# A change to a kernel

A Trainium2 kernel in raw Bass. Each change is traced through the code before it is run; then its result is given, and at the end why.

## The inputs

From the reference program:

~~~python
kernel_name = 'mk_macaron_d1_jaxref_r8_23a6ed'
~~~

The reference program's inputs, by name, type and shape:

~~~text
L0_attn_x: float32 [8, 1024, 128]
L0_attn_ln_scale: float32 [128]
L0_attn_ln_bias: float32 [128]
L0_attn_W_hidden: float32 [128, 512]
L0_attn_b_hidden: float32 [512]
L0_attn_W_qk: float32 [128, 128]
L0_attn_b_qk: float32 [128]
L0_attn_os_weight: float32 [2, 128]
L0_attn_os_bias: float32 [2, 128]
L0_attn_W_out: float32 [256, 128]
L0_attn_b_out: float32 [128]
L0_ffn_gate_w: float32 [8, 128]
L0_ffn_gate_b: float32 [8]
L0_ffn_w1: float32 [8, 128, 176]
L0_ffn_b1: float32 [8, 176]
L0_ffn_w3: float32 [8, 128, 176]
L0_ffn_b3: float32 [8, 176]
L0_ffn_w2: float32 [8, 176, 128]
L0_ffn_b2: float32 [8, 128]
L0_ffn_sw1: float32 [128, 176]
L0_ffn_sb1: float32 [176]
L0_ffn_sw3: float32 [128, 176]
L0_ffn_sb3: float32 [176]
L0_ffn_sw2: float32 [176, 128]
L0_ffn_sb2: float32 [128]
~~~

## The kernel

This version passes the check below. Parts that the changes do not touch are left out, as marked.

~~~python
from contextlib import ExitStack
import numpy as np
import concourse.bass as bass
from concourse import mybir
F32 = mybir.dt.float32
F32R = mybir.dt.float32r
I32 = mybir.dt.int32
ALU = mybir.AluOpType
ACT = mybir.ActivationFunctionType
AX = mybir.AxisListType
B, N, D = 8, 1024, 128
E, H, HID = 8, 176, 256
P = 128
KT = N // P
HALF = N // 2
# ... lines 16 to 18 left out
W_UL, W_A, W_B, EW = UP, 2 * UP, 2 * UP + D, 2 * UP + 3 * D
# ... lines 20 to 22 left out
BROWS = H - P
WS = 2 * HID + D + 2 * D
O_QK, O_OUT = 2 * HID, 2 * HID + D
C_LNS, C_LNB, C_BQK, C_BG, C_QW, C_KW, C_QB, C_KB, C_HB, C_GB = 0, 1, 2, 3, 5, 6, 7, 8, 9, 10
# ... lines 27 to 42 stand in the diff
        self.first_tile = first_tile
        self.first_of_next = f * B + batches[-1] + 1
def make_groups():
    out, k = [], 0
    for f in range(2):
        tile = 0
        for batches in GROUPS[f]:
            out.append(Group(k, f, batches, tile))
            tile += out[-1].n_tiles
            k += 1
# ... lines 53 to 61 stand in the diff
         act_b=14, order=14, rank=15, down=15, select=16, residual=16, prefix=17, place=18,
# ... lines 63 to 69 stand in the diff
           qk=-6, silu_qk=-5, make_q0=-4, v0=-4, make_k0=-3, silu_v0=-3, make_k1=-1, v1=-1, silu_v1=0, make_q1=1,
# ... lines 71 to 75 left out
EXP_START = 50
WEIGHTS = dict(last_a=0, high_a=1, low_a=3, last_e=6, high_e=8, high_down=10, low_e=12, high_s=14, low_s=22)
# ... lines 78 to 84 stand in the diff
            slots.append([])
        slots[k].append(stage)
    def prep(k, i):
# ... lines 88 to 91 left out
        if i % B == g.batches[-1]:
            for s in range(2):
                at(k + steps["place"] + TABLE[i // B] + s, "table", g, s)
    def comb(k, i):
# ... lines 96 to 101 stand in the diff
    for name, k in WEIGHTS.items():
        at(k, "weights", name)
# ... lines 104 to 106 left out
    first, second = [g for g in GS if g.f == 0]
    for n, b in enumerate(first.batches):
        comb(EXP_START + first.n_tiles + EXP_LAG + 1 + 9 * n, b)
    base = EXP_START + len(TILES[0]) + 8
# ... lines 111 to 119 left out
    for b in range(B):
        prep(base + b * ATT_PERIOD + PREP_START, B + b)
# ... lines 122 to 134 stand in the diff
                weights(*a)
            elif stage == "prep":
                prep(*a)
            elif stage == "table":
                table(*a)
            elif stage == "exp":
# ... lines 141 to 146 stand in the diff
                score(*a)
            elif stage in ("value", "value_first") and value:
                value(*a)
EARLY = ("times_g0", "times_g1", "residual0", "residual1", "residual", "times_a", "shift", "place")
LATE = ("times_b",)
def vector_order(stage):
    if stage[0] == "exp":
        return 0
# ... lines 155 to 161 stand in the diff
    def __init__(self, tensor, full, free):
        self.t, self.full, self.free, self.fills, self.uses = tensor, full, free, 0, 0
# ... lines 164 to 167 left out
        self.t, self.full, self.free, self.filled, self.freed = bank.t, bank.full, bank.free, bank.fills, bank.uses
class Tick:
    def __init__(self, sem):
        self.sem, self.n = sem, 0
    def up(self):
        self.n += 1
        return self.sem, 1
COMB = {}
for slot in SLOTS:
# ... lines 177 to 182 stand in the diff
        def sb(name, shape, dt=F32):
            words = 1
            for s in shape[1:]:
                words *= s
            t = nc.alloc_sbuf_tensor_at(name, shape, dt, offset=top[0])
            top[0] += -(-words * 4 // 64) * 64
            return t
        def sem(name):
            return ctx.enter_context(nc.semaphore(name))
        def ps(name, shape):
            return ctx.enter_context(nc.psum_tensor(name, shape, F32))
        rp = [Bank(ps(f"rp{k}", [P, N])[:, 0:N], sem(f"rp_full{k}"), sem(f"rp_free{k}")) for k in range(2)]
        accs = ps("accs", [P, N])
        acc = [Bank(accs[:, k * HALF:(k + 1) * HALF], sem(f"acc_full{k}"), sem(f"acc_free{k}")) for k in range(2)]
# ... lines 197 to 204 stand in the diff
        top[0] = here
# ... lines 206 to 213 left out
        const = sb("const", [P, NCONST])
        tri, ones = sb("tri", [P, P], F32R), sb("ones", [P, P], F32R)
        zero = sb("zero", [P, ST])
        ident, margin = const[:, K_ID:K_ID + P], const[:, K_MARGIN:K_MARGIN + E * E]
        erow = const[:, K_E:K_E + E]
        st = [sb(f"st{k}", [P, KT, 6]) for k in range(2)]
        mv = [sb(f"mv{k}", [P, KT, 2]) for k in range(4)]
# ... lines 221 to 228 stand in the diff
        mx, sm, rc = sb("mx", [P, KT]), sb("sm", [P, KT]), sb("rc", [P, KT])
        mp = sb("mp", [P, 2, KT * E])
        sel = sb("sel", [P, KT * E], F32R)
        upto = sb("upto", [P, KT * E], F32R)
# ... lines 233 to 239 stand in the diff
        ev, lv = sb("ev", [1, NTMAX]), sb("lv", [1, NTMAX])
        tab = [sb(f"tab{g.k}", [1, 2 * NTMAX + E], I32) for g in GS]
# ... lines 242 to 245 left out
        ms = sb("ms", [P, 2, GMAX * KT * E])
# ... lines 247 to 253 stand in the diff
        here = top[0]
        es_h = [sb(f"es_h{k}", [P, ST], F32R) for k in range(2)]
        es_l = [sb(f"es_l{k}", [P, ST], F32R) for k in range(2)]
        yo = [sb(f"yo{k}", [P, 2, D]) for k in range(4)]
        after = top[0]
        top[0] = here
        ua = [sb(f"ua{k}", [P, N]) for k in range(2)]
        assert top[0] >= after
        over = top[0]
# ... lines 263 to 269 left out
        (axf, ax_l), (kf, k_l), (qf, q_l) = (split(k, N) for k in ("ax_l", "k_l", "q_l"))
        vf = sb("vf", [P, KT * HID])
# ... lines 272 to 277 stand in the diff
        wsf, bvf = sb("wsf", [P, WS]), sb("bvf", [1, HID])
        warm = sb("warm", [P, 1])
        assert max(top[0], end) <= nc.sbuf_usable_end, (top[0], end, nc.sbuf_usable_end)
        x_loaded = [sem(f"x_loaded{b}") for b in range(B)]
        consts_loaded, cols_loaded, wa_loaded, we_loaded, w2_loaded, ws_loaded = (
            sem(k) for k in ("consts_loaded", "cols_loaded", "wa_loaded", "we_loaded", "w2_loaded", "ws_loaded"))
        bv_loaded = sem("bv_loaded")
        spare_done, zero_done, scattered = sem("spare_done"), sem("zero_done"), [sem(f"scattered{k}") for k in range(3)]
# ... lines 286 to 291 stand in the diff
            sem(k) for k in ("wa_ready", "we_ready", "w2_ready", "ws_ready", "bv_ready"))
        norm, route, xsum, tabs = Tick(sem("norm")), Tick(sem("route")), Tick(sem("xsum")), Tick(sem("tabs"))
        xn_done, xna_done, xh_done, lg_done, sl_done = (sem(k) for k in ("xn_done", "xna_done", "xh_done", "lg_done", "sl_done"))
        upto_done = sem("upto_done")
        sel_done, carry_done, idx_done, tab_done, row_done = (
            sem(k) for k in ("sel_done", "carry_done", "idx_done", "tab_done", "row_done"))
# ... lines 298 to 300 left out
        comb_done, bias_done = sem("comb_done"), sem("bias_done")
        axh_done, axl_done, kqf_done, kqh_done, kql_done = (
            sem(k) for k in ("axh_done", "axl_done", "kqf_done", "kqh_done", "kql_done"))
        a_done, av_done = sem("a_done"), sem("av_done")
        use = {}
        def c(k):
            return col[:, k:k + 1]
        def half(t, h):
            return t[:, h * HALF:(h + 1) * HALF]
        def tile(t, k):
            return t[:, k * P:(k + 1) * P]
        def xtile(b, t):
            return X[:, b * N + t * P:b * N + (t + 1) * P]
        def columns(at, width):
            return wb[:, 0:E * EW].rearrange("p (e w) -> p e w", w=EW)[:, :, at:at + width]
        def pair(t, at, width):
# ... lines 317 to 331 stand in the diff
            return 256 * len([j for j in range(i) if xn_no(j) == k])
        block = ctx.enter_context(nc.Block())
        @block.tensor
        def _(pe):
# ... lines 336 to 348 left out
            def take_turn(k):
                turn_next[k] += 1
                return take(turns[k][turn_next[k] % len(turns[k])])
            def product(o, ah, al, bh, bl, start=True, stop=True):
# ... lines 353 to 361 stand in the diff
                pass
            def prep(i, name):
                b, f = i % B, i // B
                mine, big = 2 * f, (None, 1)[f]
                if name in ("turn0", "turn1"):
                    h = int(name[-1])
# ... lines 368 to 374 stand in the diff
                    for h in range(2):
                        u = use["xt", i, h]
                        pe.wait_ge(u.free, u.freed)
# ... lines 378 to 422 left out
            def exp(f, s):
                tiles = TILES[f]
                turned, up = s < len(tiles), 0 <= s - 2 < len(tiles)
                if turned or up:
# ... lines 427 to 429 left out
                    if up:
                        n = BASE[f] + s - 2
                        if s - 2 < 2:
                            pe.wait_ge(use["ex", n].free, use["ex", n].freed)
                        else:
                            pe.wait_ge(esl_done, n + 1 - 2 * (f + 1))
                        if tiles[s - 2][1] == 0:
                            pe.wait_ge(tab_done, tiles[s - 2][0].k + 1)
                            pe.wait_ge(we_ready, 1)
# ... lines 439 to 448 stand in the diff
                        use["up", n] = u
# ... lines 450 to 462 left out
                if 0 <= s - 7 < len(tiles):
# ... lines 464 to 468 left out
                    pe.wait_ge(before.free, before.freed)
                    u = use["y", n] = take_turn(f)
                    for k in range(2):
                        mm(tile(u.t, k), tile(ht[n % 2], k), wd[:, bass.ds(w + W_A, D)], start=True, stop=False)
                        last = mm(tile(u.t, k), tile(ht[n % 2], 2), wd[:, bass.ds(w + W_B + k * D, D)],
# ... lines 474 to 479 stand in the diff
                    pe.wait_ge(kql_done, 4 * b + 2 + m // 2)
# ... lines 481 to 485 left out
            def value(b, m, s):
# ... lines 487 to 504 left out
            def att(b, name):
# ... lines 506 to 536 left out
                elif name in ("project0", "project1"):
# ... lines 538 to 541 left out
                    for t in range(4):
# ... lines 543 to 549 stand in the diff
            act.wait_ge(init_done, 1)
            act_fn(warm[:], zero[:, 0:1], ACT.Silu)
            def weights(name):
# ... lines 553 to 560 left out
                elif name == "high_down":
                    act.wait_ge(w2_loaded, 16)
                    down = wd[:, 0:E * EW].rearrange("p (e w) -> p e w", w=EW)
# ... lines 564 to 614 left out
            def exp(f, s):
# ... lines 616 to 641 left out
                if 0 <= s - 4 < len(tiles):
# ... lines 643 to 650 left out
                    whole, rest = hs[n % 2][:, 0:2 * P], hs[n % 2][:, 2 * P:3 * P]
                    act_fn(two(whole), u3[n % 3][:, :, 0:P], ACT.Silu)
# ... lines 653 to 658 stand in the diff
                    u = use["ax", b, h]
# ... lines 660 to 663 left out
                    act_fn(half(axf, h), u.t, ACT.Identity, bias=c(C_LNB), scale=c(C_LNS)).then_inc(u.free, 1)
# ... lines 665 to 685 left out
            def score(b, m):
# ... lines 687 to 689 left out
                if n == 0:
                    for k in range(4):
                        act.wait_ge(stored[k], 16 * len(range(k, BASE[1], 4)))
                if n >= 2:
                    act.wait_ge(av_done, n - 1)
# ... lines 695 to 701 stand in the diff
            x_at, norm_at = {}, {}
# ... lines 703 to 718 left out
            def rstd(key, one, two, steps):
# ... lines 720 to 736 left out
                    last.then_inc(*norm.up())
# ... lines 738 to 748 stand in the diff
                if name == "last_a":
                    dve.wait_ge(wa_loaded, 32)
                    v.tensor_tensor(ra[:], ra[:], la[:], ALU.subtract).then_inc(moved, 1)
                    dve.wait_ge(consts_loaded, 16)
# ... lines 753 to 777 left out
            def wide(t):
# ... lines 779 to 784 stand in the diff
                rk = te(rank[:, at * KT * E:(at + 1) * KT * E])
# ... lines 786 to 793 left out
                elif name in ("norm0", "norm1"):
                    h = int(name[-1])
                    k = xn_no(i)
                    if h == 0:
                        if scattered_by(i, k):
# ... lines 799 to 805 stand in the diff
                    dve.wait_ge(xh_done, 2 * i + h + 1)
                    v.tensor_tensor(half(xt_l, h), u.t, half(xt_h, h).bitcast(F32), ALU.subtract).then_inc(u.free, 1)
                elif name == "shift":
# ... lines 809 to 811 left out
                    v.tensor_reduce(dn[:], both, AX.X, ALU.add).then_inc(u.free, 1)
# ... lines 813 to 856 left out
                elif name == "place":
# ... lines 858 to 861 left out
                    v.scalar_tensor_tensor(posf[:], erow.unsqueeze(1).to_broadcast([P, KT, E]), float(g.stride),
                                           te(u.t[:, 0:KT * E]), ALU.mult, ALU.add).then_inc(u.free, 1)
# ... lines 864 to 868 left out
                    else:
# ... lines 870 to 875 stand in the diff
                    dve.wait_ge(route.sem, route.n)
                    if g.k >= 2 and b == g.batches[0]:
                        for k in range(3):
                            dve.wait_ge(scattered[k], scattered_by(GS[g.k - 2].first_of_next, k))
# ... lines 880 to 887 stand in the diff
                    dve.wait_ge(route.sem, route.n)
                    v.tensor_reduce(w12[i][:], mp[:].rearrange("p j (t e) -> p (j t) e", e=E), AX.X, ALU.add)\
                        .then_inc(*route.up())
                elif name == "times_a":
                    u, third = use["first_a", i], use["third_a", i]
                    dve.wait_ge(third.free, third.freed)
# ... lines 894 to 905 left out
            def table(g, k):
# ... lines 907 to 937 left out
                v.tensor_scalar(lv[:], lv[:], float(ST), None, ALU.mult).then_inc(*tabs.up())
                dve.wait_ge(tabs.sem, tabs.n)
                v.scalar_tensor_tensor(t[:, 0:n], ev[:], float(g.stride), lv[:], ALU.mult, ALU.add)
# ... lines 941 to 946 stand in the diff
                dve.wait_ge(tabs.sem, tabs.n)
                v.scalar_tensor_tensor(sh[:], sh[:], float(ST), eo[:], ALU.mult, ALU.subtract).then_inc(*tabs.up())
# ... lines 949 to 963 left out
            def exp(f, s):
                tiles = TILES[f]
                x_tile, up = 0 <= s - 1 < len(tiles), 0 <= s - 3 < len(tiles)
                if x_tile:
# ... lines 968 to 970 left out
                    if up:
                        dve.wait_ge(u3_done, BASE[f] + s - 2)
                    last = v.tensor_tensor(two(es_l[n % 2]), pair(u.t, UP, P), two(es_h[n % 2]).bitcast(F32), ALU.subtract)
                    if up:
# ... lines 975 to 980 stand in the diff
                    dve.wait_ge(u3_done, n + 1)
                    if x_tile:
                        dve.wait_ge(esl_done, BASE[f] + s - 2 * (f + 1))
                    v.tensor_tensor(u3[n % 3][:], pair(u.t, 0, H), u3[n % 3][:], ALU.mult).then_inc(u.free, 1)
                if 0 <= s - 8 < len(tiles):
# ... lines 986 to 994 stand in the diff
                b, at = i % B, 4 * COMB[i] + s
                dve.wait_ge(gathered[at % 4], 64 * (at // 4 + 1))
                dve.wait_ge(*x_at[b])
                for j in range(2):
                    for q in range(2):
                        t = 2 * s + q
                        last = v.scalar_tensor_tensor(xtile(b, t), yg[:, at % 4, q, j, :], w12[i][:, j * KT + t:j * KT + t + 1],
                                                      xtile(b, t), ALU.mult, ALU.add)
                    if j == 0:
                        last.then_inc(*xsum.up())
# ... lines 1005 to 1010 stand in the diff
# ... lines 1011 to 1056 left out
                elif name in ("residual0", "residual1"):
# ... lines 1058 to 1061 left out
                    part = X[:, b * N + h * HALF:b * N + (h + 1) * HALF]
                    v.tensor_tensor(part, u.t, part, ALU.add).then_inc(u.free, 1)
                    x_at[b] = (u.free, u.freed)
                elif name == "add_bias":
# ... lines 1066 to 1072 stand in the diff
            gp.memset(zero[:], 0.0).then_inc(init_done, 1)
            for k in range(3):
                gp.memset(xn[k][:], 1.0)
            for k in range(2):
                rest = two(hs[k][:, 2 * P:3 * P])
                gp.memset(rest[:, :, BROWS + 1:64], 0.0)
                last = gp.memset(rest[:, :, BROWS:BROWS + 1], 1.0)
# ... lines 1080 to 1097 stand in the diff
                    return
                g = group_of(i)
                at = 4 * COMB[i] + s
                if s == 0:
                    pool.wait_ge(row_done, g.k + 1)
                    done = BASE[g.f] + g.first_tile + g.n_tiles
                    for k in range(4):
                        pool.wait_ge(stored[k], 16 * len(range(k, done, 4)))
                if at >= 4:
                    pool.wait_ge(comb_done, at - 3)
                for q in range(2):
                    for j in range(2):
                        place = bass.IndirectOffsetOnAxis(ap=row[g.k][:, g.batches.index(i % B), j, 2 * s + q:2 * s + q + 1], axis=0)
                        gp.indirect_dma_start(out=yg[:, at % 4, q, j, :], out_offset=None, in_=ys[g.k], in_offset=place)\
# ... lines 1112 to 1118 stand in the diff
                sp.dma_start(X[:, b * N:(b + 1) * N], x_batch(x, b)).then_inc(x_loaded[b], 16)
            load_x(0)
            sp.dma_start(ra[:], raw_a).then_inc(wa_loaded, 16)
            sp.dma_start(la[:], last_a).then_inc(wa_loaded, 16)
            sp.dma_start(const[:], consts).then_inc(consts_loaded, 16)
            sp.dma_start(col[:], cols).then_inc(cols_loaded, 16)
            load_x(1)
            sp.dma_start(re[:], raw_e).then_inc(we_loaded, 16)
            sp.dma_start(le[:], last_e).then_inc(we_loaded, 16)
            sp.dma_start(r2[:], raw2).then_inc(w2_loaded, 16)
            sp.dma_start(wsf[:], wsmall).then_inc(ws_loaded, 16)
            sp.dma_start(bvf[:], bv_in).then_inc(bv_loaded, 16)
# ... lines 1131 to 1139 stand in the diff
                pass
            def table(g, k):
                if k == 0:
                    return
                sp.wait_ge(tab_done, g.k + 1)
# ... lines 1145 to 1151 stand in the diff
                if j == 0:
                    for k in range(3):
                        sp.wait_ge(scattered[k], scattered_by(g.f * B + g.batches[-1] + 1, k))
                    sp.wait_ge(zero_done, 16 * E * (g.k + 1))
                    sp.wait_ge(spare_done, 16 * len(GS))
# ... lines 1157 to 1170 stand in the diff
                    sp.wait_ge(u.free, u.freed)
# ... lines 1172 to 1184 stand in the diff
           L0_ffn_gate_b, L0_ffn_w1, L0_ffn_b1, L0_ffn_w3, L0_ffn_b3, L0_ffn_w2, L0_ffn_b2, L0_ffn_sw1,
# ... lines 1186 to 1188 left out
    def arr(a):
        return np.ascontiguousarray(a, np.float32)
    def zeros(*shape):
        return np.zeros(shape, np.float32)
    def with_bias(w, b):
        rows = np.concatenate([w[:D - 1], b.reshape(1, -1)])
        last = np.concatenate([np.repeat(w[D - 1:], D - 1, axis=0), zeros(1, w.shape[1])])
# ... lines 1196 to 1201 left out
    raw_a, last_a = with_bias(np.concatenate([s1, s3, arr(L0_ffn_gate_w).T, ends], axis=1),
                              np.concatenate([c1, c3, zeros(E), ends_b]))
    raw_e, last_e = with_bias(np.concatenate([a for e in range(E) for a in (w1[e], w3[e])], axis=1),
                              np.concatenate([a for e in range(E) for a in (b1[e], b3[e])]))
    downs, biases = list(w2) + [s2], list(b2) + [c2]
    rest = [np.concatenate([w[P:], b.reshape(1, D), zeros(64 - BROWS - 1, D)] * 2) for w, b in zip(downs, biases)]
    raw2 = np.concatenate([w[:P] for w in downs] + rest, axis=1)
    osw, osb, bh = arr(L0_attn_os_weight), arr(L0_attn_os_bias), arr(L0_attn_b_hidden)
    one = zeros(P)
    one[BROWS] = 1.0
    one_cols = [L0_attn_ln_scale, L0_attn_ln_bias, L0_attn_b_qk, bh[HID:HID + P], bh[HID + P:],
                osw[0], osw[1], osb[0], osb[1], one]
# ... lines 1214 to 1224 stand in the diff
        "x": arr(L0_attn_x), "cols": arr(cols), "consts": arr(consts), "raw_a": raw_a, "last_a": last_a,
        "raw_e": raw_e, "last_e": last_e, "raw2": arr(raw2), "wsmall": arr(wsmall), "bv_in": bh[:HID].reshape(1, HID),
    }
    nc = bacc.Bacc("TRN2", target_bir_lowering=False, num_devices=1)
    args = [nc.dram_tensor(k, a.shape, mybir.dt.from_np(a.dtype), kind="ExternalInput").ap()
            for k, a in arrays.items()]
    out = nc.dram_tensor("out", (B, N, D), F32, kind="ExternalOutput").ap()
    build(nc, *args, out)
    got = run_bass_kernel_spmd(nc, [arrays], core_ids=[0])
    return got.results[0]["out"]
~~~

## The check

Each version is built for the chip and then run in the instruction-level simulator with its race detector on. The run must end, and the outputs must be finite and agree with the reference within bounds. A version can fail by a data race, a semaphore race, a deadlock, NaN or inf, wrong values, a read of memory that it has not written, or a refusal by the build. The simulator fills memory that was never written with NaN and refuses most reads of bytes that still belong to an earlier tile.

## Change 1, to the kernel above

~~~diff
--- before.py
+++ after.py
@@ -27,16 +27,20 @@
 C_BOR = C_GB + E
 NCOL = C_BOR + D
 ST = 256
-GROUPS = [[[0, 1, 2, 3], [4, 5, 6, 7]], [[0, 1, 2, 3], [4, 5, 6, 7]]]
+GROUPS = [[[0, 1, 2, 3], [4, 5, 6, 7]], [[0, 1, 2, 3, 4], [5, 6, 7]]]
 NTMAX = 48
 K_ID, K_MARGIN, K_TRI, K_ONES, K_E, K_J = 0, P, P + E * E, 2 * P + E * E, 3 * P + E * E, 3 * P + E * E + E
 K_STEP = K_J + NTMAX
-NCONST = K_STEP + KT * E
+K_TOKEN = K_STEP + KT * E
+K_ZERO = K_TOKEN + KT
+XW = D + 2
+NCONST = K_ZERO + 2 * XW
 class Group:
     def __init__(self, k, f, batches, first_tile):
         self.k, self.f, self.batches = k, f, batches
         self.cap = len(batches) * N
         self.stride = self.cap + ST
+        self.width = XW if f else D
         self.n_tiles = 2 * self.cap // ST + E - 1
         self.spare = E * self.stride
         self.rows = self.spare + (E - 1) * ST
@@ -53,9 +57,11 @@
     return out
 GS = make_groups()
 GMAX = max(len(g.batches) for g in GS)
+TRASH = 2 * GMAX * N
 TILES = [[(g, j) for g in GS if g.f == f for j in range(g.n_tiles)] for f in range(2)]
 BASE = [0, len(TILES[0])]
 EXP_LAG = 10
+SENT_RING, INFO_RING, SUM_RING = 8, 16, 12
 PREP = [
     dict(stats0=0, stats1=1, rstd=2, root=3, norm0=6, norm1=7, turn0=7, split0=8, turn1=8, split1=9, logits=10, third_a=10,
          third=11, shift=11, first_a=11, silu=12, times_a=12, rest=12, third_b=13, act_a=13, softmax=13, times_b=13,
@@ -63,7 +69,7 @@
          weights=19),
     dict(stats0=0, stats1=1, rstd=2, root=3, norm0=4, norm1=5, turn0=6, split0=7, turn1=8, split1=9, logits=10,
          third_a=11, shift=11, silu=12, third=12, first_a=13, softmax=13, times_a=14, order=14, rank=15, act_a=15,
-         select=16, rest=16, third_b=17, times_b=17, prefix=17, act_b=18, place=18, down=19, residual=20, weights=20),
+         select=16, rest=16, third_b=17, times_b=17, prefix=17, act_b=18, weights=17, place=18, down=19, residual=20, second=23),
 ]
 TABLE = [1, 6]
 ATT = dict(stats=-21, rstd=-18, norm0=-13, norm1=-12, turn0=-11, scale0=-10, split0=-9, turn1=-9, scale1=-8, split1=-7,
@@ -78,7 +84,7 @@
 def group_of(i):
     return next(g for g in GS if g.f == i // B and i % B in g.batches)
 def schedule():
-    rank = ["exp", "score", "value", "att", "weights", "prep", "table", "value_first", "comb"]
+    rank = ["exp", "score", "value", "att", "weights", "prep", "table", "value_first", "comb", "sum"]
     slots = []
     def at(k, *stage):
         while len(slots) <= k:
@@ -96,6 +102,13 @@
         for s in range(4):
             at(k + 2 * s, "comb", i, "collect", s)
             at(k + 2 * s + 3, "comb", i, "add", s)
+    def sums(k, g, lag):
+        n = 0
+        for b in g.batches:
+            for s in range(4):
+                at(k + n, "sum", B + b, "load", s)
+                at(k + n + lag, "sum", B + b, "add", s)
+                n += 1
     def experts(k, f):
         for s in range(len(TILES[f]) + EXP_LAG):
             at(k + s, "exp", f, s)
@@ -122,13 +135,11 @@
     base += 8 * ATT_PERIOD
     experts(base, 1)
     first, second = [g for g in GS if g.f == 1]
-    for n, b in enumerate(first.batches):
-        comb(base + first.n_tiles + EXP_LAG + 1 + 9 * n, B + b)
-    for n, b in enumerate(second.batches):
-        comb(base + len(TILES[1]) + EXP_LAG + 8 * n, B + b)
+    sums(base + first.n_tiles + EXP_LAG + 8, first, 3)
+    sums(base + len(TILES[1]) + EXP_LAG + 8, second, SUM_RING)
     return [sorted(slot, key=lambda stage: rank.index(stage[0])) for slot in slots]
 SLOTS = schedule()
-def run(weights, prep, table, exp, comb, att, score=None, value=None, order=None):
+def run(weights, prep, table, exp, comb, sums, att, score=None, value=None, order=None):
     for slot in SLOTS:
         for stage, *a in sorted(slot, key=order) if order else slot:
             if stage == "weights":
@@ -141,6 +152,8 @@
                 exp(*a)
             elif stage == "comb":
                 comb(*a)
+            elif stage == "sum":
+                sums(*a)
             elif stage == "att":
                 att(*a)
             elif stage == "score" and score:
@@ -155,7 +168,7 @@
     name = stage[2] if stage[0] in ("att", "prep") else ""
     if name in EARLY:
         return 1
-    return 3 if name in LATE or stage[0] == "prep" and name in ("split0", "split1") else 4 if stage[0] == "comb" else 2
+    return 3 if name in LATE or stage[0] == "prep" and name in ("split0", "split1") else 4 if stage[0] in ("comb", "sum") else 2
 def scalar_order(stage):
     return stage[0] == "score"
 class Bank:
@@ -177,6 +190,7 @@
     for stage in slot:
         if stage[0] == "comb" and stage[2:] == ("collect", 0):
             COMB[stage[1]] = len(COMB)
+SUMS = {B + b: n for n, b in enumerate(b for g in GS if g.f for b in g.batches)}
 def build(nc, x, cols, consts, raw_a, last_a, raw_e, last_e, raw2, wsmall, bv_in, out):
     with ExitStack() as ctx:
         top = [-(-nc.sbuf_base // 64) * 64]
@@ -197,8 +211,8 @@
         m0 = Bank(ps("m0", [P, HALF])[:, 0:HALF], sem("m0_full"), sem("m0_free"))
         m1 = Bank(ps("m1", [P, HALF])[:, 0:HALF], sem("m1_full"), sem("m1_free"))
         turns = [[m0, m1, acc[0], acc[1]], [m0, acc[0], acc[1]], [m1]]
-        xs = [nc.dram_tensor(f"xs{g.k}", (g.rows, D), F32).ap() for g in GS]
-        ys = [nc.dram_tensor(f"ys{g.k}", (g.n_tiles * ST, D), F32).ap() for g in GS]
+        xs = [nc.dram_tensor(f"xs{g.k}", (g.rows, g.width), F32).ap() for g in GS]
+        ys = [nc.dram_tensor(f"ys{g.k}", (TRASH + ST if g.f else g.n_tiles * ST, D), F32).ap() for g in GS]
         X = sb("X", [P, B * N])
         here = top[0]
         wd = sb("wd", [P, NB])
@@ -221,8 +235,8 @@
         ri = [sb(f"ri{k}", [P, KT], I32) for k in range(4)]
         vv = [sb(f"vv{k}", [P, KT]) for k in range(4)]
         t1, t2 = sb("t1", [P, KT]), sb("t2", [P, KT])
-        xn = [sb(f"xn{k}", [P, N]) for k in range(3)]
-        xna = xn[2]
+        xn = [sb(f"xn{k}", [P, KT * XW]) for k in range(3)]
+        xna = xn[2][:, 0:N]
         xt_h, xt_l = sb("xt_h", [P, N], F32R), sb("xt_l", [P, N], F32R)
         lg, sl, dn, ex, sc, bi, posf = (sb(k, [P, KT, E]) for k in ("lg", "sl", "dn", "ex", "sc", "bi", "posf"))
         rank = sb("rank", [P, GMAX * KT * E])
@@ -233,7 +247,7 @@
         carry = sb("carry", [P, E], F32R)
         w12 = [sb(f"w12_{i}", [P, 2 * KT]) for i in range(2 * B)]
         idx = [sb(f"idx{k}", [P, GMAX, 2, KT], I32) for k in range(2)]
-        row = [sb(f"row{g.k}", [P, GMAX, 2, KT], I32) for g in GS]
+        row = [sb(f"row{g.k}", [P, GMAX, 2, KT], I32) for g in GS if g.f == 0]
         cnt, tf, cum, sh, eo = (sb(k, [P, E]) for k in ("cnt", "tf", "cum", "sh", "eo"))
         ti = sb("ti", [P, E], I32)
         shift = sb("shift", [P, 2 * GMAX * KT])
@@ -247,7 +261,9 @@
         top[0] = here
         yg = sb("yg", [P, 4, 2, 2, D])
         assert 2 * NTMAX * E + 2 * GMAX * KT * E <= 16 * D
-        xld = [sb(f"xld{k}", [P, ST]) for k in range(4)]
+        xld = [sb(f"xld{k}", [P, 2 * XW]) for k in range(4)]
+        ids = [sb(f"ids{k}", [P, 2], I32) for k in range(INFO_RING)]
+        factor = [sb(f"factor{k}", [P, 2]) for k in range(INFO_RING)]
         u3 = [sb(f"u3_{k}", [P, 2, H]) for k in range(3)]
         hs = [sb(f"hs{k}", [P, 3 * P]) for k in range(2)]
         ht = [sb(f"ht{k}", [P, 3 * P]) for k in range(2)]
@@ -272,6 +288,9 @@
         gate = [sb(f"gate{k}", [P, N]) for k in range(2)]
         end = top[0]
         top[0] = over
+        yz = sb("yz", [P, SUM_RING * 4 * D])
+        assert SUM_RING * 4 * D <= 6 * N and SENT_RING * ST <= KT * HID
+        top[0] = over
         ra, la = sb("ra", [P, NA]), sb("la", [P, NA])
         re, le = sb("re", [P, E * UP]), sb("le", [P, E * UP])
         r2 = sb("r2", [P, 2 * (E + 1) * D])
@@ -286,6 +305,9 @@
         loaded = [sem(f"loaded{k}") for k in range(4)]
         stored = [sem(f"stored{k}") for k in range(4)]
         gathered = [sem(f"gathered{k}") for k in range(4)]
+        sent = [sem(f"sent{k}") for k in range(SENT_RING)]
+        collected = [sem(f"collected{k}") for k in range(SUM_RING)]
+        info_done, second_done, sum_done = sem("info_done"), sem("second_done"), sem("sum_done")
         out_stored = sem("out_stored")
         init_done, cast_done, moved, w_hi = sem("init_done"), sem("cast_done"), sem("moved"), sem("w_hi")
         wa_ready, we_ready, w2_ready, ws_ready, bv_ready = (
@@ -317,15 +339,21 @@
             return t[:].rearrange("p (k w) -> p k w", k=2)[:, :, at:at + width]
         def two(t):
             return t[:].rearrange("p (k w) -> p k w", k=2)
+        def leaving(m):
+            return vf[:, m % SENT_RING * ST:(m % SENT_RING + 1) * ST]
         def downs(k, first, n):
             at = (k * (E + 1) + first) * D
             return r2[:, at:at + n * D].rearrange("p (e w) -> p e w", w=D)
+        def empty(g):
+            return const[:, K_ZERO:K_ZERO + 2 * XW] if g.f else zero[:]
         def slot_rows(t, at):
             return t[bass.ds(at, ST), :].rearrange("(p k) d -> p (k d)", p=P)
         def x_batch(t, b):
             return t[b].rearrange("(p t) d -> p (t d)", p=P)
         def by_tile(t):
             return t[:].rearrange("p (e t) -> p t e", e=E)
+        def xn_tile(i, t, width):
+            return xn[xn_no(i)][:, t * XW:t * XW + width]
         def xn_no(i):
             return i % 3 if i < B else i % 2
         def scattered_by(i, k):
@@ -353,9 +381,9 @@
                 mm(o, ah, bh, start=start, stop=False)
                 mm(o, al, bh, start=False, stop=False)
                 return mm(o, ah, bl, start=False, stop=stop)
-            def turn(u, src, n):
+            def turn(u, src, n, stride=P):
                 for k in range(n):
-                    last = nc.tensor.transpose(tile(u.t, k), tile(src, k), ident)
+                    last = nc.tensor.transpose(tile(u.t, k), src[:, k * stride:k * stride + P], ident)
                 last.then_inc(u.full, 1)
                 return u
             def weights(name):
@@ -368,7 +396,7 @@
                     if i == 0 and h == 0:
                         pe.wait_ge(consts_loaded, 16)
                     pe.wait_ge(xn_done, 2 * i + h + 1)
-                    use["xt", i, h] = turn(take_turn(mine), half(xn[xn_no(i)], h), 4)
+                    use["xt", i, h] = turn(take_turn(mine), xn[xn_no(i)][:, 4 * h * XW:], 4, XW)
                 elif name == "logits":
                     if i == 0:
                         pe.wait_ge(wa_ready, 1)
@@ -439,10 +467,11 @@
                     u = take_rp()
                     if turned:
                         n = BASE[f] + s
+                        width = tiles[s][0].width
                         use["ex", n] = u
                         for k in range(2):
                             at = k * HALF + UP
-                            last = nc.tensor.transpose(u.t[:, at:at + P], tile(xld[n % 4], k), ident)
+                            last = nc.tensor.transpose(u.t[:, at:at + P], xld[n % 4][:, k * width:k * width + P], ident)
                     if up:
                         n = BASE[f] + s - 2
                         g, j = tiles[s - 2]
@@ -474,6 +503,8 @@
                                   start=False, stop=True)
                     last.then_inc(u.full, 1)
             def comb(i, what, s):
+                pass
+            def sums(i, what, s):
                 pass
             def score(b, m):
                 if m in (0, 2, 4):
@@ -543,7 +574,7 @@
                         for k in range(2):
                             last = mm(tile(u.t, t), tile(half(gate[h], k), t), tile(wo, k), start=(k == 0), stop=(k == 1))
                     last.then_inc(u.full, 1)
-            run(weights, prep, table, exp, comb, att, score, value)
+            run(weights, prep, table, exp, comb, sums, att, score, value)
         @block.scalar
         def _(act):
             act_fn = nc.scalar.activation
@@ -653,6 +684,8 @@
                     act_fn(two(rest)[:, :, 0:BROWS], u3[n % 3][:, :, P:H], ACT.Silu).then_inc(hs_done, 1)
             def comb(i, what, s):
                 pass
+            def sums(i, what, s):
+                pass
             def att(b, name):
                 if name in ("scale0", "scale1"):
                     h = int(name[-1])
@@ -695,7 +728,7 @@
                 act_fn(ua[m % 2][:], u.t[:], ACT.Relu, scale=1.0 / N).then_inc(u.free, 1)
                 act.wait_ge(u.free, u.freed)
                 act_fn(ua[m % 2][:], ua[m % 2][:], ACT.Square).then_inc(a_done, 1)
-            run(weights, prep, table, exp, comb, att, score, order=scalar_order)
+            run(weights, prep, table, exp, comb, sums, att, score, order=scalar_order)
         @block.vector
         def _(dve):
             v = nc.vector
@@ -738,11 +771,11 @@
                 norm_at[key] = norm.n
             def low(o, a, high):
                 return v.tensor_tensor(o, a, high.bitcast(F32), ALU.subtract)
-            def normed(b, key, dst, width, h):
+            def normed(b, key, dst, width, h, stride=P):
                 m, r = mv[mv_of[key] % 4], ri[mv_of[key] % 4]
                 dve.wait_ge(norm.sem, norm_at[key])
                 for t in range(4 * h, 4 * h + 4):
-                    last = v.tensor_scalar(tile(dst, t)[:, 0:width], xtile(b, t)[:, 0:width], m[:, t, 0:1],
+                    last = v.tensor_scalar(dst[:, t * stride:t * stride + width], xtile(b, t)[:, 0:width], m[:, t, 0:1],
                                            r[:, t:t + 1].bitcast(F32), ALU.subtract, ALU.mult)
                 return last
             def weights(name):
@@ -779,6 +812,11 @@
                 return t[:].unsqueeze(2).to_broadcast([P, KT, E])
             def te(t):
                 return t.rearrange("p (t e) -> p t e", e=E)
+            def mark(i, j):
+                at = group_of(i).batches.index(i % B)
+                beside = xn[xn_no(i)][:].rearrange("p (t w) -> p t w", w=XW)
+                v.tensor_copy(beside[:, :, D + 1], w12[i][:, j * KT:(j + 1) * KT])
+                return v.tensor_scalar(beside[:, :, D], const[:, K_TOKEN:K_TOKEN + KT], float(2 * N * at + j), None, ALU.add)
             def prep(i, name):
                 b, g = i % B, group_of(i)
                 at = g.batches.index(b)
@@ -799,7 +837,7 @@
                             dve.wait_ge(scattered[k], scattered_by(i, k))
                         else:
                             dve.wait_ge(init_done, 2)
-                    normed(b, ("prep", i), xn[k], D - 1, h).then_inc(xn_done, 1)
+                    normed(b, ("prep", i), xn[k], D - 1, h, XW).then_inc(xn_done, 1)
                 elif name in ("split0", "split1"):
                     h = int(name[-1])
                     u = use["xt", i, h]
@@ -870,6 +908,9 @@
                         dve.wait_ge(carry_done, i)
                         v.tensor_tensor(carry[:], carry[:].bitcast(F32), red, ALU.add).then_inc(carry_done, 1)
                     dve.wait_ge(u.free, u.freed)
+                    if g.f:
+                        dve.wait_ge(route.sem, route.n)
+                        mark(i, 0)
                     for j in range(2):
                         last = v.scalar_tensor_tensor(te(mp[:, j, :]), rk, float(j), posf[:], ALU.is_equal, ALU.mult)
                     last.then_inc(*route.up())
@@ -880,8 +921,11 @@
                     v.tensor_reduce(idx[g.k % 2][:, at].rearrange("p j t -> p (j t)"),
                                     mp[:].rearrange("p j (t e) -> p (j t) e", e=E), AX.X, ALU.max)\
                         .then_inc(idx_done, 1)
+                elif name == "second":
+                    dve.wait_ge(scattered[xn_no(i)], scattered_by(i, xn_no(i)) + 128)
+                    mark(i, 1).then_inc(second_done, 1)
                 elif name == "weights":
-                    dve.wait_ge(idx_done, i + 1)
+                    dve.wait_ge(idx_done, i + 1 - g.f)
                     for j in range(2):
                         last = v.scalar_tensor_tensor(te(mp[:, j, :]), rk, float(j), sc[:], ALU.is_equal, ALU.mult)
                     last.then_inc(*route.up())
@@ -941,6 +985,8 @@
                 v.tensor_scalar(t[:, n:2 * n], ev[:], float(E - 1), float(EW), ALU.min, ALU.mult)
                 v.scalar_tensor_tensor(t[:, 2 * n:2 * n + E], erow[0:1], float(g.stride), cnt[0:1], ALU.mult, ALU.add)\
                     .then_inc(tab_done, 1)
+                if g.f:
+                    return
                 nb = len(g.batches) * KT
                 v.tensor_tensor(sh[:], cum[:], tf[:], ALU.subtract)
                 v.tensor_scalar(eo[:], erow, float(g.stride), None, ALU.mult).then_inc(*tabs.up())
@@ -975,6 +1021,10 @@
                         last.then_inc(esl_done, 1)
                     else:
                         last.then_inc(u.free, 1)
+                    if f:
+                        rows, r = xld[n % 4][:].rearrange("p (k w) -> p k w", w=XW), (n - BASE[1]) % INFO_RING
+                        v.tensor_copy(ids[r][:], rows[:, :, D])
+                        v.tensor_copy(factor[r][:], rows[:, :, D + 1]).then_inc(info_done, 1)
                 if up:
                     n = BASE[f] + s - 3
                     u = use["up", n]
@@ -986,9 +1036,20 @@
                     n = BASE[f] + s - 8
                     u = use["y", n]
                     dve.wait_ge(u.full, u.filled)
-                    if n >= 4:
-                        dve.wait_ge(stored[n % 4], 16 * (n // 4))
-                    v.tensor_copy(yo[n % 4][:], u.t[:, 0:2 * D].rearrange("p (k d) -> p k d", k=2)).then_inc(u.free, 1)
+                    got = u.t[:, 0:2 * D].rearrange("p (k d) -> p k d", k=2)
+                    if f == 0:
+                        if n >= 4:
+                            dve.wait_ge(stored[n % 4], 16 * (n // 4))
+                        v.tensor_copy(yo[n % 4][:], got).then_inc(u.free, 1)
+                    else:
+                        m = n - BASE[1]
+                        if m == 0:
+                            dve.wait_ge(av_done, 8 * B)
+                        if m >= SENT_RING:
+                            dve.wait_ge(sent[m % SENT_RING], 32 * (m // SENT_RING))
+                        dve.wait_ge(info_done, m + 1)
+                        v.tensor_tensor(two(leaving(m)), got, factor[m % INFO_RING][:].unsqueeze(2).to_broadcast([P, 2, D]),
+                                        ALU.mult).then_inc(u.free, 1)
             def comb(i, what, s):
                 if what == "collect":
                     return
@@ -1005,6 +1066,18 @@
                         dve.wait_ge(xsum.sem, xsum.n)
                 last.then_inc(comb_done, 1)
                 x_at[b] = (comb_done, at + 1)
+            def sums(i, what, s):
+                if what == "load":
+                    return
+                b, at = i % B, 4 * SUMS[i] + s
+                dve.wait_ge(collected[at % SUM_RING], 16 * (at // SUM_RING + 1))
+                dve.wait_ge(*x_at[b])
+                part = two(X[:, b * N + 2 * s * P:b * N + 2 * (s + 1) * P])
+                got = yz[:, at % SUM_RING * 4 * D:(at % SUM_RING + 1) * 4 * D].rearrange("p (q j d) -> p q j d", q=2, j=2)
+                v.tensor_tensor(part, got[:, :, 0, :], part, ALU.add).then_inc(*xsum.up())
+                dve.wait_ge(xsum.sem, xsum.n)
+                v.tensor_tensor(part, got[:, :, 1, :], part, ALU.add).then_inc(sum_done, 1)
+                x_at[b] = (sum_done, at + 1)
             def att(b, name):
                 if name == "stats":
                     stats(b, ("att", b), range(KT))
@@ -1066,7 +1139,7 @@
                     part = X[:, b * N:(b + 1) * N].rearrange("p (t d) -> p t d", d=D)
                     v.tensor_tensor(part, part, col[:, C_BOR:C_BOR + D].unsqueeze(1).to_broadcast([P, KT, D]), ALU.add)\
                         .then_inc(bias_done, 1)
-            run(weights, prep, table, exp, comb, att, order=vector_order)
+            run(weights, prep, table, exp, comb, sums, att, order=vector_order)
         @block.gpsimd
         def _(pool):
             gp = nc.gpsimd
@@ -1080,18 +1153,34 @@
             last.then_inc(init_done, 1)
             def weights(name):
                 pass
+            def scatter(i, j):
+                g = group_of(i)
+                for t in range(KT):
+                    at = bass.IndirectOffsetOnAxis(ap=idx[g.k % 2][:, g.batches.index(i % B), j, t:t + 1], axis=0)
+                    gp.indirect_dma_start(out=xs[g.k], out_offset=at, in_=xn_tile(i, t, g.width), in_offset=None)\
+                        .then_inc(scattered[xn_no(i)], 16)
             def prep(i, name):
-                b, g = i % B, group_of(i)
+                g = group_of(i)
                 if name == "place":
                     pool.wait_ge(idx_done, i + 1)
-                    for j in range(2):
-                        for t in range(KT):
-                            at = bass.IndirectOffsetOnAxis(ap=idx[g.k % 2][:, g.batches.index(b), j, t:t + 1], axis=0)
-                            gp.indirect_dma_start(out=xs[g.k], out_offset=at, in_=tile(xn[xn_no(i)], t), in_offset=None)\
-                                .then_inc(scattered[xn_no(i)], 16)
+                    scatter(i, 0)
+                    if g.f == 0:
+                        scatter(i, 1)
+                elif name == "second":
+                    pool.wait_ge(second_done, i - B + 1)
+                    scatter(i, 1)
             def table(g, k):
                 pass
             def exp(f, s):
+                if f and 0 <= s - 9 < len(TILES[f]):
+                    m = s - 9
+                    u = use["y", BASE[f] + m]
+                    pool.wait_ge(u.free, u.freed)
+                    for k in range(2):
+                        at = bass.IndirectOffsetOnAxis(ap=ids[m % INFO_RING][:, k:k + 1], axis=0)
+                        gp.indirect_dma_start(out=ys[TILES[f][m][0].k], out_offset=at, in_=tile(leaving(m), k), in_offset=None)\
+                            .then_inc(sent[m % SENT_RING], 16)
+            def sums(i, what, s):
                 pass
             def comb(i, what, s):
                 if what == "add":
@@ -1112,7 +1201,7 @@
                             .then_inc(gathered[at % 4], 16)
             def att(b, name):
                 pass
-            run(weights, prep, table, exp, comb, att)
+            run(weights, prep, table, exp, comb, sums, att)
         @block.sync
         def _(sp):
             def load_x(b):
@@ -1131,9 +1220,10 @@
             for b in range(2, B):
                 load_x(b)
             sp.wait_ge(init_done, 1)
+            sp.wait_ge(consts_loaded, 16)
             for g in GS:
                 rest = xs[g.k][g.spare:g.rows, :].rearrange("(k p r) d -> p k (r d)", p=P, r=2)
-                sp.dma_start(rest, zero[:].unsqueeze(1).to_broadcast([P, E - 1, ST])).then_inc(spare_done, 16)
+                sp.dma_start(rest, empty(g).unsqueeze(1).to_broadcast([P, E - 1, 2 * g.width])).then_inc(spare_done, 16)
             def weights(name):
                 pass
             def prep(i, name):
@@ -1145,7 +1235,7 @@
                 for e in range(E):
                     at = 2 * NTMAX + e
                     first = sp.value_load(tab[g.k][0:1, at:at + 1], min_val=0, max_val=g.rows - ST)
-                    sp.dma_start(slot_rows(xs[g.k], first), zero[:]).then_inc(zero_done, 16)
+                    sp.dma_start(slot_rows(xs[g.k], first), empty(g)).then_inc(zero_done, 16)
             def load(f, at):
                 g, j = TILES[f][at]
                 n = BASE[f] + at
@@ -1157,14 +1247,16 @@
                 if n >= 4:
                     before = use["ex", n - 4]
                     sp.wait_ge(before.full, before.filled)
+                if f and at >= 4:
+                    sp.wait_ge(info_done, at - 3)
                 first = sp.value_load(tab[g.k][0:1, j:j + 1], min_val=0, max_val=g.rows - ST)
-                sp.dma_start(xld[n % 4][:], slot_rows(xs[g.k], first)).then_inc(loaded[n % 4], 16)
+                sp.dma_start(xld[n % 4][:, 0:2 * g.width], slot_rows(xs[g.k], first)).then_inc(loaded[n % 4], 16)
             def exp(f, s):
                 tiles = TILES[f]
                 for at in (range(4) if s == 0 else (s + 3,)):
                     if at < len(tiles):
                         load(f, at)
-                if 0 <= s - 9 < len(tiles):
+                if f == 0 and 0 <= s - 9 < len(tiles):
                     n = BASE[f] + s - 9
                     g, j = tiles[s - 9]
                     u = use["y", n]
@@ -1172,13 +1264,27 @@
                     sp.dma_start(ys[g.k][j * ST:(j + 1) * ST, :].rearrange("(p k) d -> p (k d)", p=P), yo[n % 4][:].rearrange("p k d -> p (k d)"))\
                         .then_inc(stored[n % 4], 16)
             def comb(i, what, s):
-                if i >= B and what == "add" and s % 2:
-                    b, h = i - B, s // 2
-                    sp.wait_ge(comb_done, 4 * COMB[i] + s + 1)
+                pass
+            def sums(i, what, s):
+                b, g, at = i % B, group_of(i), 4 * SUMS[i] + s
+                if what == "load":
+                    if b == g.batches[0] and s == 0:
+                        sp.wait_ge(av_done, 8 * B)
+                        for k in range(SENT_RING):
+                            sp.wait_ge(sent[k], 32 * len(range(k, g.first_tile + g.n_tiles, SENT_RING)))
+                    if at >= SUM_RING:
+                        sp.wait_ge(sum_done, at - SUM_RING + 1)
+                    first = 2 * N * g.batches.index(b)
+                    mine = ys[g.k][first:first + 2 * N, :].rearrange("(p r) d -> p (r d)", p=P)
+                    ring = slice(at % SUM_RING * 4 * D, (at % SUM_RING + 1) * 4 * D)
+                    sp.dma_start(yz[:, ring], mine[:, 4 * D * s:4 * D * (s + 1)]).then_inc(collected[at % SUM_RING], 16)
+                elif s % 2:
+                    h = s // 2
+                    sp.wait_ge(sum_done, at + 1)
                     sp.dma_start(half(x_batch(out, b), h), half(X[:, b * N:(b + 1) * N], h)).then_inc(out_stored, 16)
             def att(b, name):
                 pass
-            run(weights, prep, table, exp, comb, att)
+            run(weights, prep, table, exp, comb, sums, att)
             sp.wait_ge(out_stored, 32 * B)
 def kernel(L0_attn_x, L0_attn_ln_scale, L0_attn_ln_bias, L0_attn_W_hidden, L0_attn_b_hidden, L0_attn_W_qk,
            L0_attn_b_qk, L0_attn_os_weight, L0_attn_os_bias, L0_attn_W_out, L0_attn_b_out, L0_ffn_gate_w,
@@ -1214,11 +1320,15 @@
     cols = np.concatenate([arr(a).reshape(P, 1) for a in one_cols]
                           + [np.repeat(arr(a).reshape(1, -1), P, axis=0) for a in (L0_ffn_gate_b, L0_attn_b_out)], axis=1)
     margin = np.triu(np.full((E, E), np.finfo(np.float32).tiny, np.float32)).reshape(1, E * E)
+    empty = zeros(P, 2, XW)
+    empty[:, :, D] = TRASH + np.arange(ST).reshape(P, 2)
+    empty = empty.reshape(P, 2 * XW)
     consts = np.concatenate([np.eye(P, dtype=np.float32), np.repeat(margin, P, axis=0),
                              np.triu(np.ones((P, P), np.float32), 1) - 1, np.ones((P, P), np.float32),
                              np.repeat(np.arange(E, dtype=np.float32).reshape(1, E), P, axis=0),
                              np.repeat(np.arange(NTMAX, dtype=np.float32).reshape(1, NTMAX), P, axis=0),
-                             np.tile((np.arange(KT) > 0).astype(np.float32), (P, E))], axis=1)
+                             np.tile((np.arange(KT) > 0).astype(np.float32), (P, E)),
+                             2 * np.arange(N, dtype=np.float32).reshape(P, KT), empty], axis=1)
     wo = arr(L0_attn_W_out).reshape(2, P, D).transpose(1, 0, 2).reshape(P, 2 * D)
     wsmall = np.concatenate([arr(L0_attn_W_hidden), arr(L0_attn_W_qk), wo], axis=1)
     arrays = {
~~~

### Trace

1. The diff, hunk by hunk.
 - Constants: f=1 groups become 5 and 3 batches. `XW`=130, `K_TOKEN`, `K_ZERO` and `TRASH`=10240 are new, with rings 8, 16 and 12.
 - PREP[1]: `weights` moves from 20 to 17; `second=23` is new.
 - Schedule: `sums` replaces `comb` for f=1.
 - DRAM: f=1 `xs` is 130 wide; f=1 `ys` has 10496 rows.
 - SBUF: `xn` stride is 130, `xld` is 260 wide, `ids` and `factor` are new, `yz` is laid at `over`, and `leaving` lies in `vf`. f=1 has no `row`.
 - Semaphores: `sent`, `collected`, `info_done`, `second_done`, `sum_done`.
 - PE: `turn` takes a stride, and transposes slice by width.
 - Vector: `mark`, the early `weights`, a table return for f=1, ids copies, scaling by `factor`, and `sums`.
 - Pool: the scatter is split in two, and results are scattered to `ys`.
 - SP: empty rows carry trash ids, the f=1 store goes, and `sums` loads and stores.
 - Host: three blocks are appended to `consts`.

2. Sizes. The first f=1 group has cap 5120 and 40+7=47 tiles, within `NTMAX` 48. The second has 24+7=31, so f=1 keeps 78 tiles. The assertion gives 2*48*8+2*5*8*8=1408, below 2048. `yz` needs 12*512=6144=6*N words, and 8*256=2048 equals `KT*HID`. New SBUF is roughly 4 KiB per partition; the total cannot be formed. There are 23 new semaphores; the full count is not printed.

3. Does the strided `xn` keep its bias column? `memset(xn[k][:], 1.0)` fills all 1040 words. `normed(..., D - 1, h, XW)` writes columns 0 to 126 of each 130, leaving column 127 at 1.0. `turn` with `4 * h * XW` and stride 130 reads 128 columns; for h=1, k=3 this is 910 to 1037. The f=0 scatter takes `xn_tile(i, t, 128)`. `xna` is the first 1024 columns with stride P. Consistent.

4. Does early `weights` read finished data? It runs in slot 17, after `rank` in 15 and `select` in 16. The waits inside those two are left out. Its guard `idx_done, i + 1 - g.f` is i: the previous batch's `place` has finished with `mp`. The first write to `mp` and the reduction to `w12` are separated by a route wait. `place` in slot 18 waits `route.sem` again before `mark(i, 0)` reads `w12` and before `mp` is rewritten. `EARLY` reorders only inside a slot, so 17 precedes 18.

5. Does the pool see the marks? `mark(i, 0)` precedes the reduction that increments `idx_done`, and VectorE is a strict FIFO by the Trainium skill's PSUM page. Each half-scatter is 8 DMAs, 128 counts. `second` waits `scattered_by + 128`, and the other 128 can be issued only after `second_done`, so no other increment can meet that wait. Pool waits `i - B + 1`, which is 1 for i=8 and 8 for i=15. The buffer is reused at i+2, whose `norm0` waits for both halves. That stage must follow `second(i)`: 2*ATT_PERIOD+4 > 23. ATT_PERIOD is left out; 10 or more satisfies it.

6. Are ids right? `K_TOKEN` holds 2*(8p+t) and `mark` adds 2048*at+j. Batch loads view 2048 rows as 16 per partition; slice s takes rows 4s to 4s+3, meaning tokens 2s and 2s+1 with both j. This matches `"p (q j d)"` and the X slice at `2 * s * P`. The largest real id is 10239. Empty rows have ids 10240 to 10495 and factor 0. All are exact in fp32.

7. Is every loaded `xs` row written at width 130? Scattered rows carry 130 words, the tail fill has 2*130 words per partition, and the spare view is `[P, 7, 260]`. SP waits `consts_loaded` before the spare fill. The first-tile load waits for all scatters, `zero_done` and `spare_done`.

8. The xld ring. PE reads `k*130`, and Vector copies columns 128 and 129 after its work on the same tile. A load at `at` replaces tile at-4 and waits `info_done >= at-3`, that tile's copy. For at=4 the value is 1. The first four loads wait on PE for the f=0 tiles.

9. The ids ring of 16. Tile m+16's ids are written in step m+17. In step m+16 Vector stores m+8 after waiting `sent >= 32*((m+8)//8)`, meaning tile m's scatters finished reading. For m=0, ids[0] is rewritten in step 17, after step 16 waited 32. It is tight by one step, but closed.

10. `vf` reuse. At m=0 Vector waits `av_done, 8 * B`, all attention values. Slot 0 is rewritten at m=8 after 32, two DMAs of 16. Pool waits the bank's `u.free`, which the scaling instruction increments, before it scatters. `info_done, m+1` covers the factor read.

11. Could SP, Pool and Vector close a cycle? SP's step-s load needs Vector's step-s copy of tile s-1, whose load was issued in step s-4. Pool's step s needs Vector's step s-1; Vector's step s needs scatters issued in step s-7. Every edge points back.

12. `sums`. For the first group SP waits `sent[k]` over 47 tiles: k=0 gives 6*32=192, k=7 gives 5*32=160. Tile 48 cannot add to `sent[0]` until Vector has met 192. Load 12 waits `sum_done >= 1`. In the second group, load 32 shares its slot with add 20; the wait is for 21, and add 20 depends on an earlier load. Adds are split by `xsum`, and a store at odd s waits `at+1`. `out_stored` reaches 32*8. `yz` lies over attention buffers, released by the `av_done` wait; the exact list under it is partly left out.

13. The removed f=1 waits: `stored` no longer moves in f=1. The f=0 waits on it count only to `BASE[1]` or below. The table's early return for f=1 follows the `tab_done` increment, and `row_done` is read only by f=0 `comb`.

14. Do scatters into `ys` overlap? Within one DMA, trash ids for a fixed k differ in p, so no index repeats, as the Trainium skill's DMA page requires. Across tiles, padded tails all begin at `TRASH`, and unused tiles write all 256 trash rows. Tiles closer than 8 apart have no wait between these writes, and the DMA page orders nothing between them. The bytes are real DRAM overlap, but the slice `first:first + 2 * N` never reaches row 10240, so no value depends on them. The base kernel already leaves `xs` scatters unordered against fills of the same tensor, so an indirect destination is not charged as the whole tensor. Whether rows are charged one by one is not shown.

15. Weighing. Values, rings, counts and lifetimes close. The riskiest new access is the overlapping trash write, harmless to results by `mine = ys[g.k][first:first + 2 * N, :]`; a data race reported there is the main alternative. The next risks are the hidden period and the space total. The forecast is a pass, with B as the rival.

Verdict before the run: it passes the check (chance of passing: 66 in 100).

### Result

The version failed with a data race.

~~~text
RaceCondition: Single-core race (core 0)
WRITE(ys2) without proper synchronization with prior op WRITE(ys2) that updates sent6 to 96, but this WRITE only waited on sent6 >= 64. Both are SDMA packets (numbered per (queue, engine) ring, over the whole run, in the order their producers registered them): prior is packet #429 on SWDGE queue 0 (qPoolDynamic) engine 8; current is packet #434 on SWDGE queue 0 (qPoolDynamic) engine 8: same ring (engine 8), but no packet from #429 up to (not including) #434 carries DMB or WB, and a bit on the later packet itself orders nothing before it. Remedy: DMB or WB on the earlier packet (or one between  [cut]
Prior Instruction I-21268 :  PL DMACopy out=[dt.float32@ys2_set:[[128, 10496], [1, 128]]] in=[dt.float32@vf_203_set+1664:[[2048, 128], [1, 128]], dt.int32@ids6_151_set+1:[[2, 128], [1, 1]], R[Pool_last_index_21266]] queue=qPoolDynamic mode=Copy oob_is_err=True cce_op=AluOpType.bypass single_packet=False ant_dge_precooked=False  update:S[sent6]+=16
Current Instruction I-21286 :  PL DMACopy out=[dt.float32@ys2_set:[[128, 10496], [1, 128]]] in=[dt.float32@vf_203_set+256:[[2048, 128], [1, 128]], dt.int32@ids9_154_set:[[2, 128], [1, 1]], R[Pool_last_index_21284]] queue=qPoolDynamic mode=Copy oob_is_err=True cce_op=AluOpType.bypass single_packet=False ant_dge_precooked=False  update:S[sent1]+=16
~~~

## Trying a fix

Step 14 found this. `sent6` to 96 with `ids6+1` is tile 22, k=1; `ids9` with `sent1` is tile 25, k=0. Both write `ys2` trash, knowing only `sent6` >= 64; the remedy is cut. A repair must separate trash rows of tiles fewer than `SENT_RING` apart.

~~~diff
--- before.py
+++ after.py
@@ -213,5 +213,5 @@
         turns = [[m0, m1, acc[0], acc[1]], [m0, acc[0], acc[1]], [m1]]
         xs = [nc.dram_tensor(f"xs{g.k}", (g.rows, g.width), F32).ap() for g in GS]
-        ys = [nc.dram_tensor(f"ys{g.k}", (TRASH + ST if g.f else g.n_tiles * ST, D), F32).ap() for g in GS]
+        ys = [nc.dram_tensor(f"ys{g.k}", (TRASH + SENT_RING * ST if g.f else g.n_tiles * ST, D), F32).ap() for g in GS]
         X = sb("X", [P, B * N])
         here = top[0]
@@ -1024,5 +1024,8 @@
                     if f:
                         rows, r = xld[n % 4][:].rearrange("p (k w) -> p k w", w=XW), (n - BASE[1]) % INFO_RING
-                        v.tensor_copy(ids[r][:], rows[:, :, D])
+                        q = r % SENT_RING
+                        at = K_TOKEN + 2 * (q // 2)
+                        v.scalar_tensor_tensor(ids[r][:], const[:, at:at + 2], float(TRASH + q % 2), rows[:, :, D],
+                                               ALU.add, ALU.min)
                         v.tensor_copy(factor[r][:], rows[:, :, D + 1]).then_inc(info_done, 1)
                 if up:
@@ -1322,5 +1325,5 @@
     margin = np.triu(np.full((E, E), np.finfo(np.float32).tiny, np.float32)).reshape(1, E * E)
     empty = zeros(P, 2, XW)
-    empty[:, :, D] = TRASH + np.arange(ST).reshape(P, 2)
+    empty[:, :, D] = TRASH + SENT_RING * ST
     empty = empty.reshape(P, 2 * XW)
     consts = np.concatenate([np.eye(P, dtype=np.float32), np.repeat(margin, P, axis=0),
~~~

Token columns 2*(q//2) and the next, plus q%2, give each ring position 256 trash rows of its own among 2048. The minimum keeps every real id, since it lies below `TRASH`. Tiles eight apart share rows but are ordered by the `sent` wait before `leaving` is rewritten. No SBUF or semaphore is added. The main risk is a fault in `sums` or the `yz` overlay, partly left out, that the race hid. Chance of passing: 80 in 100.

The patched version passed the check.

The run confirms that the unordered overlap in `ys` is gone and that no further fault shows in the check; the patched version was not run on a chip. The patch cures the fault: tiles fewer than eight apart now name different dump rows. It gives up DRAM, 2048 dump rows in place of 256 in each `ys` of the second FFN. "A repair must separate trash rows" is too strong: Pool waits on `sent` of the nearer tiles would also do, at the price of overlap.

## Why change 1 failed

The rule is that two writes of the same bytes need an order, whether or not anybody reads them. The message applies it to two packets of one ring, and the Trainium skill's DMA page likewise says that an earlier descriptor on the same engine's queue need not have finished its write when a later one completes.

Before the change each second-FFN tile was stored to rows of its own, `j * ST:(j + 1) * ST`, so no two stores into `ys` could meet.

Chip results would not change: `sums` reads no row beyond 10239, so only the checker objects.

The trace in hindsight. Step 14 went wrong. It found the shared rows and wrote "Tiles closer than 8 apart have no wait between these writes", then set it aside because "no value depends on them". It assumed that a write whose value nobody reads is not charged, although the check lists a data race as a failure by itself.

The same step argued that an indirect destination is not charged as the whole tensor, and left open whether rows are charged. If they are, these collide. The patched version passes with the same indirect scatters once the rows of nearby tiles differ.

Step 15 repeated the error with "harmless to results" and ranked the pass above a data race. The sent counts of steps 9 and 12 hold on recount. Two slips did not bear on the result: step 1 counts three blocks appended to `consts` where the diff appends two, and step 12 names a load 32, but `at` ends at 31, so the second group's loads 20 to 31 all come before add 20 and their `sum_done` waits need only adds of the first group.

To carry over. When padded rows are scattered to a shared dump area, check that DMAs in flight together name different rows or are ordered by a wait. That nobody reads the dump protects the values, not the race check.
